# A change to a kernel

A Trainium2 kernel in raw Bass. Each change is traced through the code before it is run; then its result is given, and at the end why.

## The inputs

From the reference program:

~~~python
kernel_name = 'mk_adaln_ffn_d2_seqx_r4_a1afc7'
~~~

The reference program's inputs, by name, type and shape:

~~~text
x: float32 [32, 64, 1024]
cond_128: float32 [32, 128]
fside_S_0: float32 [64]
L0_cond_weight: float32 [64, 16, 9]
L0_cond_c_weight: float32 [64, 128]
L0_ffn_weight: float32 [1024, 1024]
L0_ffn_bias: float32 [1024]
L0_ffn_lora_A: float32 [3, 16, 1024]
L0_ffn_lora_B: float32 [3, 1024, 16]
L0_ffn_lora_start_indices: int32 [4]
L1_cond_W0: float32 [128, 128]
L1_cond_b0: float32 [128]
L1_cond_W1: float32 [128, 128]
L1_cond_b1: float32 [128]
L1_cond_W2: float32 [128, 8]
L1_cond_b2: float32 [8]
L1_cond_weight: float32 [8, 64, 64, 1]
L1_cond_bias_k: float32 [8, 64]
L1_ffn_A: float32 [64, 16, 1024]
L1_ffn_B: float32 [64, 1024, 16]
L1_ffn_Wr: float32 [64, 1024]
~~~

## The kernel

This version passes the check below. Parts that the changes do not touch are left out, as marked.

~~~python
from contextlib import ExitStack
import concourse.bass as bass
from concourse import mybir
# ... lines 4 to 9 stand in the diff
P = 128
NB, C, L = 32, 64, 1024
GROUPS = 4
GB = NB // GROUPS
NT = GB * C // P
TOK = NT * P
CG, CI, TAPS = 4, 16, 9
PH = 8
Q = L // PH
NCH = L // P
HALF = 512
KR_E, RANK, TOPK = 64, 16, 16
LORA = 3 * 16
FIRST = (("ident", 128), ("cond", 32), ("c_weight", 64), ("fside", 1), ("frow", 64), ("b0", 1), ("b1", 1), ("w2", 8), ("b2", 8))
LATER = (("mix_b", 64), ("batch_row", 32), ("adapter", 1), ("one", 1), ("mix_w", 512))
LORA_LO = 64
LORA_M = LORA_LO + LORA
# ... lines 27 to 45 left out
def adaln_ffn_kernel(nc, conv_x, x, taps, pieces, first_consts, hidden_w, later_consts, lora_a, lora_b,
                     starts, wr, expand, spread, out):
    with ExitStack() as ctx:
        def sb(name, shape, dt=F32):
            return ctx.enter_context(nc.sbuf_tensor(name, shape, dt))
        def sem(name):
            return ctx.enter_context(nc.semaphore(name))
# ... lines 53 to 55 left out
        x1 = sb("x1", [P, NT, L])
# ... lines 57 to 62 left out
        partial = sb("partial", [P, 2, HALF])
        toep = sb("toep", [P, CG, 2, P])
        ones = sb("ones", [P, P])
        cond_bc = sb("cond_bc", [P, GB, C])
        mixb_bc = sb("mixb_bc", [P, GB, C])
        agg = sb("agg", [P, NT, C])
# ... lines 69 to 76 stand in the diff
        lora_s2 = sb("lora_s2", [P, TOK], F32R)
        lora_mask = sb("lora_mask", [P, NB])
        top = sb("top", [P, NT, 16])
        left = sb("left", [P, 2, NT, KR_E])
        expd = sb("expd", [P, NT, KR_E])
        gate = sb("gate", [P, NT, KR_E])
        stat = sb("stat", [P, 3, NT])
# ... lines 84 to 88 left out
        hid = sb("hid", [P, 2, NB])
        ctx_t = sb("ctx_t", [P, GB])
        biases = sb("biases", [NB, 2, C])
        att = sb("att", [NB, 3, KC])
        attstat = sb("attstat", [NB, 3])
        att_t = sb("att_t", [P, NB])
        att_pair = sb("att_pair", [P, NB // 2, KC])
        def columns(tile, names, name):
            at = 0
            for n, w in names:
                if n == name:
                    return tile[:, at:at + w]
                at += w
        ident, cond_t, cw_t, fs, frow, b0s, b1s, w2s, b2s = (columns(consts1, FIRST, n) for n, _ in FIRST)
# ... lines 103 to 108 stand in the diff
        w1s = gate[:, 2:4, :].rearrange("p t e -> p (t e)")
        hidden_stage = gate[:, :, :].rearrange("p t e -> p (t e)")
        att_diag = expd[:, :, :].rearrange("p t e -> p (t e)").rearrange("p (b k) -> p b k", k=KC)
        reached = left[:, 0, 0:2, :].rearrange("p t e -> p (t e)").rearrange("p (n b) -> p n b", b=NB)
        count = left[:, 0, 2, :].rearrange("p (n b) -> p n b", b=NB)
        lora_b_stage = x1[:, 1, :]
        diag = x1[0:C, 2, 0:GB * C].rearrange("p (b c) -> p b c", b=GB)
        banks = [ctx.enter_context(nc.psum_tensor(f"bank{i}", [P, HALF], F32)) for i in range(8)]
# ... lines 117 to 119 left out
        s_later = sem("s_later")
        s_starts = sem("s_starts")
        s_lora_a = sem("s_lora_a")
        s_lora_b = sem("s_lora_b")
        s_wr = sem("s_wr")
        s_ones = sem("s_ones")
# ... lines 126 to 129 left out
        s_p_att = sem("s_p_att")
# ... lines 131 to 136 left out
        s_const_hi = sem("s_const_hi")
# ... lines 138 to 140 left out
        s_adapter = sem("s_adapter")
        s_const_lo = sem("s_const_lo")
# ... lines 143 to 165 left out
        s_conv = sem("s_conv")
        s_lora_h = sem("s_lora_h")
# ... lines 168 to 173 stand in the diff
        s_mix = sem("s_mix")
        s_item = sem("s_item")
# ... lines 176 to 186 left out
        s_gate_hi = sem("s_gate_hi")
        s_gates_out = sem("s_gates_out")
# ... lines 189 to 194 stand in the diff
        def step_used(eng, g, n):
            if n < 14:
# ... lines 197 to 240 left out
        def _(sp):
            def load_raw(r, piece):
                sp.dma_start(raw[:, r % RAWS, :], pieces[piece]).then_inc(s_raw[r % RAWS], 16)
# ... lines 244 to 246 left out
            def load_x(g, th, h):
                cols = slice(h * HALF, (h + 1) * HALF)
# ... lines 249 to 254 left out
            def store(g, t, h, read):
                sp.wait_ge(s_o, g * 22 + read)
                cols = slice(h * HALF, (h + 1) * HALF)
# ... lines 258 to 265 left out
            def cond_bias(g):
                sp.wait_ge(s_item, g * ITEMS + CONV0 + GB)
# ... lines 268 to 270 left out
            def mix_bias(g):
                sp.wait_ge(s_item, g * ITEMS + MIX0 + NCH)
# ... lines 273 to 275 left out
            def first_raw(n):
                sp.dma_start(raw_first(n), pieces[n]).then_inc(s_raw[n % 3], 16)
            def load_weights(unit, i):
                piece = (0, 0, 16, 16)[unit] + (0, 4, 2, 6)[i] + unit % 2
                sp.dma_start(raw_weights(unit, i), pieces[piece]).then_inc(s_comb_in[i], 16)
            def keep_weights(unit, step):
                i = (0, 1, 3, 2)[step]
                at = (0, 0, 8, 8)[unit] + 2 * step + unit % 2
                sp.wait_ge(s_comb_lo, 4 * unit + step + 1)
                sp.dma_start(kept[at, 0], kept_hi(unit, i).bitcast(F32)).then_inc(s_comb[i], 16)
                sp.dma_start(kept[at, 1], kept_lo(unit, i).bitcast(F32)).then_inc(s_comb[i], 16)
# ... lines 287 to 294 left out
            sp.dma_start(hidden_stage, hidden_w).then_inc(s_hidden_w, 16)
# ... lines 296 to 299 left out
            sp.dma_start(starts_i[:, :], starts.to_broadcast([P, 4])).then_inc(s_starts, 16)
            first_raw(1)
            sp.dma_start(consts2[:, :], later_consts).then_inc(s_later, 16)
            sp.dma_start(lora_a_raw, lora_a).then_inc(s_lora_a, 16)
            first_raw(2)
            sp.dma_start(lora_b_stage, lora_b).then_inc(s_lora_b, 16)
            sp.dma_start(wr_raw, wr).then_inc(s_wr, 16)
            def first_group():
# ... lines 308 to 314 left out
                next_raw(4)
                sp.wait_ge(s_lo, CONV0 + GB)
# ... lines 317 to 323 stand in the diff
                    for th in range(2):
                        load_x(0, th, h)
                next_raw(6)
                next_raw(7)
                sp.wait_ge(s_out_ctx, 16)
# ... lines 329 to 333 left out
                for i in range(4):
                    sp.wait_ge(s_comb_in[i], 16)
# ... lines 336 to 351 left out
                for i in range(4):
                    sp.wait_ge(s_comb_in[i], 32)
# ... lines 354 to 379 left out
            def group(g, last):
# ... lines 381 to 421 left out
                if g == 1:
                    for i in range(4):
                        sp.wait_ge(s_comb[i], 32 * 4)
# ... lines 425 to 458 left out
            for i in range(4):
                sp.wait_ge(s_stored[i], 32 * GROUPS)
        @block.gpsimd
# ... lines 462 to 471 stand in the diff
                    nonlocal step
                    ins.then_inc(s_adapter, 1)
                    step += 1
                    if wait:
                        pool.wait_ge(s_adapter, step)
                pool.wait_ge(s_later, 16)
                pool.wait_ge(s_starts, 16)
                then(pool.tensor_copy(starts_f[:, :], starts_i[:, :]))
                for n in range(4):
                    then(pool.tensor_scalar(reached[:, n, :], brow, starts_f[:, n:n + 1], None, ALU.is_ge), n == 3)
                low, high, least = count[:, 0, :], count[:, 1, :], lora_mask[:, :]
                then(pool.tensor_scalar(low, reached[:, 0, :], -1.0, 2.0, ALU.mult, ALU.add))
                then(pool.tensor_tensor(low, low, reached[:, 1, :], ALU.mult))
                then(pool.tensor_tensor(low, low, reached[:, 0, :], ALU.add))
                then(pool.tensor_tensor(high, reached[:, 3, :], low, ALU.subtract), False)
                then(pool.tensor_scalar(least, reached[:, 2, :], 3.0, None, ALU.mult))
# ... lines 488 to 494 stand in the diff
                for k in range(KC):
                    weight = att_pair[:, at, k:k + 1].to_broadcast([P, NT, C])
                    matrix = mixw[:, k:k + 1, :].to_broadcast([P, NT, C])
                    if k == 0:
                        pool.tensor_tensor(agg[:, :, :], weight, matrix, ALU.mult).then_inc(s_agg, 1)
                    else:
                        pool.tensor_tensor(agg_part[:, :, :], weight, matrix, ALU.mult).then_inc(s_agg, 1)
                        pool.wait_ge(s_agg, step + 2 * k)
                        pool.tensor_tensor(agg[:, :, :], agg[:, :, :], agg_part[:, :, :], ALU.add).then_inc(s_agg, 1)
                        pool.wait_ge(s_agg, step + 2 * k + 1)
            def onto_diagonal():
                for b in range(2):
# ... lines 507 to 522 stand in the diff
        def _(act):
            load_taps(act, 0)
            load_taps(act, 2)
            act.dma_start(consts1[:, :], first_consts).then_inc(s_first, 16)
            def split_raw(g, n):
                r = RAW_AT[n]
                raw_landed(act, g, r)
                act.activation(piece_hi[:, n % SLOTS, :], raw[:, r % RAWS, :], ACT.Copy).then_inc(s_piece_hi, 1)
            def split_hi(g, item, to, of):
                act.wait_ge(s_item, g * ITEMS + item + 1)
                act.activation(to, of, ACT.Copy).then_inc(s_hi, 1)
            def conv_hi(g, b):
                split_hi(g, CONV0 + b, u_conv(u_hi, b), u_conv(work, b))
            def sums_hi(g, at):
                for i, done in ((S1, 1), (S2, 3), (S4, 4), (S3, 4)):
                    act.wait_ge(s_sum, g * 8 - 8 + at + done)
                    of = (quarter(1, 1), quarter(0, 0), quarter(1, 0), quarter(0, 1))[i]
                    act.activation(sum_part(v_hi, i), of, ACT.Copy).then_inc(s_sum_hi, 1)
            def first_product(g, stage, to):
# ... lines 542 to 545 left out
                for s in range(2):
                    won(act, g, stage, 0, s)
# ... lines 548 to 556 stand in the diff
            def gates_exp(g):
                act.wait_ge(s_topk, 7 * g + 3)
                for t in range(NT):
                    act.activation(expd[:, t, :], left[:, 1, t, :], ACT.Exp,
                                   bias=stat[:, 0, t:t + 1]).then_inc(s_exp, 1)
            def gates_out(g, bank):
                act.wait_ge(s_gate_t, g + 1)
                act.activation(gate_t, banks[bank][0:KR_E, :], ACT.Copy).then_inc(s_gate_hi, 1)
                act.wait_ge(s_gate_hi, g + 1)
                act.dma_start(gates, gate_t).then_inc(s_gates_out, 16)
            def spread_gates(c):
                rows = gates[c * 8:(c + 1) * 8, None, :].to_broadcast([8, RANK, TOK])
                act.dma_start(gate_x[:, c % GATES, :], rows).then_inc(s_gate_x[c % GATES], 16)
# ... lines 570 to 573 left out
            def combined_hi(unit, step):
                i = (0, 1, 3, 2)[step]
                act.wait_ge(s_comb_sum, 4 * unit + step + 1)
                act.activation(kept_hi(unit, i), raw_weights(unit, i), ACT.Copy).then_inc(s_comb_hi, 1)
            def first_group():
                def hidden(n):
# ... lines 580 to 582 left out
                    act.activation(hid[:, n, :], banks[0][:, 0:NB], ACT.Gelu, bias=(b0s, b1s)[n]).then_inc(s_hid, 1)
                def spread_first():
                    act.wait_ge(s_p_ctx_bc, 1)
                    act.activation(cond_bc[:, :, :].rearrange("p b c -> p (b c)"), banks[1][:, :],
                                   ACT.Copy).then_inc(s_ctx_bc, 1)
                def biases_out(n, ready, step, done):
                    act.wait_ge(ready, step)
                    act.dma_start(spread[n:n + 1, :].rearrange("a (b c) -> (a b) c", c=C), biases[:, n, :]).then_inc(done, 16)
                def mix_bias():
                    act.wait_ge(s_out_mixb, 16)
                    act.dma_start(mixb_bc[:, :, :].rearrange("p b c -> p (b c)"),
                                  spread[1:2, 0:GB * C].to_broadcast([P, GB * C])).then_inc(s_mixb_bc, 16)
                def logits_exp():
                    act.wait_ge(s_att, 1)
# ... lines 597 to 608 stand in the diff
                    if n >= SLOTS:
                        piece_used(act, n - SLOTS)
                    act.activation(piece_hi[:, n % SLOTS, :], raw_first(n), ACT.Copy).then_inc(s_piece_hi, 1)
                hidden(0)
                spread_first()
                for b in range(GB):
# ... lines 615 to 621 left out
                    if b == 4:
                        split_first(1)
# ... lines 624 to 630 stand in the diff
                split_first(4)
# ... lines 632 to 637 stand in the diff
                    combined_hi(0, step)
                split_first(7)
# ... lines 640 to 681 left out
            def group(g, last):
# ... lines 683 to 688 left out
                        act.wait_ge(s_conv, g * GB + 1)
                        split_raw(g, 3)
# ... lines 691 to 696 stand in the diff
                next_split(15)
                for i, c in enumerate(CHUNKS):
# ... lines 699 to 731 left out
            first_group()
            for g in range(1, GROUPS):
# ... lines 734 to 740 stand in the diff
                dve.tensor_tensor(piece_lo[:, n % SLOTS, :], raw[:, r % RAWS, :],
                                  piece_hi[:, n % SLOTS, :].bitcast(F32), ALU.subtract).then_inc(s_piece_lo, 1)
            def split_lo(g, item, to, of, hi):
                dve.wait_ge(s_hi, g * ITEMS + item + 1)
                dve.tensor_tensor(to, of, hi, ALU.subtract).then_inc(s_lo, 1)
            def conv_item(b, bank):
                bias = cond_bc[:, b:b + 1, :].rearrange("p a (g o) -> p (a g) o", g=CG)
                dve.tensor_tensor(u_conv(work, b),
                                  banks[bank][:, :].rearrange("p (g j o) -> p g j o", g=CG, j=PH),
                                  bias[:, :, None, :].to_broadcast([P, CG, PH, CI]), ALU.add).then_inc(s_item, 1)
            def conv_lo(g, b):
                split_lo(g, CONV0 + b, u_conv(u_lo, b), u_conv(work, b), u_conv(u_hi, b).bitcast(F32))
            def masked(g, bank):
                dve.wait_ge(s_lora_h, g + 1)
                mask = lora_mask[0:LORA_M, bass.ds(g * GB, GB)]
                dve.tensor_tensor(lora_h[0:LORA_M, :].rearrange("p (b c) -> p b c", b=GB),
# ... lines 757 to 766 stand in the diff
            def add_partial(bank, s, done):
                dve.tensor_tensor(partial[:, s, :], partial[:, s, :], banks[bank][:, :], ALU.add).then_inc(done, 1)
            def mix_item(g, i, c, bank):
                dve.wait_ge(s_mix, g * NCH + i + 1)
                dve.tensor_tensor(work[:, c, :], banks[bank][:, :], mixb_bc[:, :, :].rearrange("p b c -> p (b c)"),
                                  ALU.add).then_inc(s_item, 1)
            def mix_lo(g, i, c):
                split_lo(g, MIX0 + i, v_lo[:, c, :], work[:, c, :], v_hi[:, c, :].bitcast(F32))
            def choose(g, bank):
                dve.wait_ge(s_score_n, g + 1)
                scores = left[:, 1, :, :]
                dve.tensor_reduce(scores.rearrange("p t e -> p (t e)"),
                                  banks[bank][:, :].rearrange("p (t a e) -> p t e a", t=NT, a=2), AX_X,
                                  ALU.add).then_inc(s_topk, 1)
# ... lines 781 to 786 left out
                dve.tensor_scalar(stat[:, 0, :], top[:, :, 0:1].rearrange("p t a -> p (t a)"), -1.0, None,
                                  ALU.mult).then_inc(s_topk, 1)
# ... lines 789 to 805 left out
                for t in range(NT):
                    last = dve.scalar_tensor_tensor(out=expd[:, t, :], in0=left[:, 1, t, :], scalar=NEG,
                                                    in1=expd[:, t, :], op0=ALU.is_equal, op1=ALU.mult,
                                                    accum_out=stat[:, 1, t:t + 1])
                last.then_inc(s_topk, 1)
                dve.wait_ge(s_topk, 7 * g + 7)
                dve.reciprocal(stat[:, 2, :], stat[:, 1, :]).then_inc(s_recip, 1)
                dve.wait_ge(s_recip, g + 1)
                for t in range(NT):
                    dve.tensor_scalar(gate[:, t, :], expd[:, t, :], stat[:, 2, t:t + 1], 2.0, ALU.mult,
                                      ALU.mult).then_inc(s_gate, 1)
            def gated(g, c, bank):
                dve.wait_ge(s_h, g * NCH + c + 1)
                dve.wait_ge(s_gate_x[c % GATES], g * (16 * NCH // GATES) + 16 * (c // GATES + 1))
                dve.tensor_tensor(work[:, c, :], banks[bank][:, :], gate_x[:, c % GATES, :], ALU.mult).then_inc(s_item, 1)
            def gated_lo(g, c):
                split_lo(g, H0 + c, u_lo[:, c, :], work[:, c, :], u_hi[:, c, :].bitcast(F32))
            def combine(unit, part=None):
                b11, b12, b21, b22 = (raw_weights(unit, i) for i in range(4))
                if part != 1:
                    for i in range(4):
                        dve.wait_ge(s_comb_in[i], 16 * (unit + 1))
                    dve.tensor_tensor(b11, b12, b11, ALU.subtract).then_inc(s_comb_sum, 1)
                    dve.tensor_tensor(b12, b22, b12, ALU.subtract).then_inc(s_comb_sum, 1)
# ... lines 830 to 832 left out
                dve.tensor_tensor(b22, b22, b11, ALU.subtract).then_inc(s_comb_sum, 1)
                dve.wait_ge(s_comb_sum, 4 * unit + 3)
                dve.tensor_tensor(b21, b21, b22, ALU.subtract).then_inc(s_comb_sum, 1)
            def combined_lo(unit, step):
                i = (0, 1, 3, 2)[step]
                dve.wait_ge(s_comb_hi, 4 * unit + step + 1)
                dve.tensor_tensor(kept_lo(unit, i), raw_weights(unit, i), kept_hi(unit, i).bitcast(F32),
                                  ALU.subtract).then_inc(s_comb_lo, 1)
            def first_group():
                def context():
                    dve.wait_ge(s_first, 16)
                    dve.wait_ge(s_p_ctx, 1)
                    dve.tensor_scalar(ctx_t[0:C, :], banks[3][0:C, 0:GB], fs[0:C], None, ALU.add).then_inc(s_ctx, 1)
                    dve.wait_ge(s_ctx, 1)
                    dve.tensor_tensor(diag, ident[0:C, None, 0:C].to_broadcast([C, GB, C]),
                                      ctx_t[0:C, :, None].to_broadcast([C, GB, C]), ALU.mult).then_inc(s_ctx, 1)
# ... lines 849 to 854 stand in the diff
                def softmax():
                    dve.wait_ge(s_att_exp, 1)
                    dve.reciprocal(attstat[:, 2:3], attstat[:, 1:2]).then_inc(s_att, 1)
                    dve.wait_ge(s_att, 2)
                    dve.tensor_scalar(att[:, 1, :], att[:, 0, :], attstat[:, 2:3], None, ALU.mult).then_inc(s_att, 1)
                    dve.wait_ge(s_att, 3)
                    dve.tensor_tensor(att_diag[0:NB], ident[0:NB, 0:NB, None].to_broadcast([NB, NB, KC]),
                                      att[:, 1, None, :].to_broadcast([NB, NB, KC]), ALU.mult).then_inc(s_mixb, 1)
                def mix_weights():
                    dve.wait_ge(s_p_att, 1)
                    dve.tensor_copy(att_t[0:KC, :], banks[6][0:KC, 0:NB]).then_inc(s_mixb, 1)
                    dve.wait_ge(s_p_att, 2)
                    both = banks[5][:, 0:NB * KC].rearrange("p (t b k) -> p t b k", b=2, k=KC)
                    dve.tensor_copy(att_pair[0:C], both[0:C, :, 0, :])
                    dve.tensor_copy(att_pair[C:P], both[C:P, :, 1, :]).then_inc(s_att, 1)
                def mix_bias():
# ... lines 871 to 877 stand in the diff
                    dve.tensor_tensor(to, of, hi.bitcast(F32), ALU.subtract).then_inc(s_const_lo, 1)
                def split_first(n):
                    dve.wait_ge(s_piece_hi, n + 1)
                    dve.tensor_tensor(piece_lo[:, n % SLOTS, :], raw_first(n),
                                      piece_hi[:, n % SLOTS, :].bitcast(F32), ALU.subtract).then_inc(s_piece_lo, 1)
                for b in range(GB):
# ... lines 884 to 888 left out
                    conv_item(b, 4 + b % 4)
                    if b:
# ... lines 891 to 896 stand in the diff
                        softmax_max()
                    if b == 6:
# ... lines 899 to 904 left out
                mix_weights()
                const_lo(1)
# ... lines 907 to 913 stand in the diff
                lora_rest(0)
                combine(0, 1)
# ... lines 916 to 920 left out
                for h in range(2):
                    for t in range(NT):
                        dve.wait_ge(s_x[2 * (t // 2) + h], 16)
                        dve.wait_ge(s_ffn, h * NT + t + 1)
                        add(banks[4 * h + t][:, :], t, h, s_f)
# ... lines 926 to 984 left out
            def group(g, last):
# ... lines 986 to 993 left out
                def sum_lo(at, i):
                    done = (1, 2, 4, 3)[i]
                    dve.wait_ge(s_sum_hi, g * 8 - 8 + at + done)
                    of = (quarter(1, 1), quarter(0, 0), quarter(1, 0), quarter(0, 1))[i]
# ... lines 998 to 1160 left out
        def _(pe):
            pe.wait_ge(s_ones, 1)
            for _ in range(WARM_UP):
                pe.matmul(banks[7][:, 0:P], ones[:, :], ones[:, :], start=True, stop=True)
            def product(to, left_hi, left_lo, right_hi, right_lo, first, last):
                pe.matmul(to, left_hi, right_hi, start=first, stop=False)
                pe.matmul(to, left_hi, right_lo, start=False, stop=False)
                return pe.matmul(to, left_lo, right_hi, start=False, stop=last)
            def split_done(g, item):
                pe.wait_ge(s_lo, g * ITEMS + item + 1)
            def columns_piece(n, c):
                return (piece_hi[:, n % SLOTS, c * HALF:(c + 1) * HALF], piece_lo[:, n % SLOTS, c * HALF:(c + 1) * HALF])
            def conv(b, bank, cg):
                for h in range(2):
                    mm = pe.matmul(banks[bank][:, cg * P:(cg + 1) * P], conv_in[:, b, cg, h:h + Q],
                                   toep[:, cg, 1 - h, :], start=(h == 0), stop=(h == 1))
                return mm
            def lora_first(g, bank):
                for k in range(NCH):
                    for part in (u_hi, u_lo):
# ... lines 1181 to 1191 stand in the diff
                    mm = pe.matmul(banks[bank][:, t * P:(t + 1) * P], x1[:, t, c * P:(c + 1) * P],
                                   blockdiag[:, t, :], start=True, stop=True)
                mm.then_inc(s_mix, 1)
            def score(g, i, c, bank):
                split_done(g, MIX0 + i)
                pe.matmul(banks[bank][:, :], wr_r[:, c, :], v_hi[:, c, :], start=(i == 0), stop=False)
                mm = pe.matmul(banks[bank][:, :], wr_r[:, c, :], v_lo[:, c, :], start=False, stop=(i == NCH - 1))
                if i == NCH - 1:
                    mm.then_inc(s_score, 1)
            def h_part(c, n, bank, ks, order):
                for k in ks:
                    cols = slice(k * P, (k + 1) * P)
                    mm = product(banks[bank][:, :], piece_hi[:, n % SLOTS, cols], piece_lo[:, n % SLOTS, cols],
# ... lines 1205 to 1218 left out
            def first_group():
                def context():
                    pe.wait_ge(s_first, 16)
                    pe.matmul(banks[3][0:C, 0:GB], cw_t, cond_t[:, 0:GB], start=True, stop=True).then_inc(s_p_ctx, 1)
# ... lines 1223 to 1239 left out
                def mix_weights():
                    pe.wait_ge(s_mixb, 1)
                    pe.wait_ge(s_item, CONV0 + 7)
                    pe.transpose(banks[6][0:KC, 0:NB], att[:, 1, :], ident[0:NB, 0:NB]).then_inc(s_p_att, 1)
                    pe.matmul(banks[5][:, 0:NB * KC], ones[0:NB, :], att_diag[0:NB].rearrange("p b k -> p (b k)"),
                              start=True, stop=True).then_inc(s_p_att, 1)
                def mix_bias():
                    pe.wait_ge(s_mixb, 2)
                    pe.wait_ge(s_later, 16)
                    pe.wait_ge(s_item, CONV0 + 5)
                    pe.matmul(banks[4][0:NB, 0:C], att_t[0:KC, :], mixb[0:KC, :], start=True, stop=True).then_inc(s_p_att, 1)
                def piece_ready(n):
                    pe.wait_ge(s_piece_lo, n + 1)
                def ffn_piece(n):
                    h, j = n // 4, n % 4
                    piece_ready(n)
# ... lines 1256 to 1261 stand in the diff
                                         u_lo[:, k, t * P:(t + 1) * P], *columns_piece(n, c), k == 0, False)
# ... lines 1263 to 1276 stand in the diff
                        piece_ready(8 + c)
                        if c == 7:
# ... lines 1279 to 1312 left out
                pe.wait_ge(s_const_lo, 1)
                lora_first(0, 4)
                ffn_piece(3)
                pe.wait_ge(s_lora_masked, 1)
                for n in range(4, 8):
                    ffn_piece(n)
                for i in range(NCH + LAG):
                    if i < NCH:
                        if i == 0:
                            pe.wait_ge(s_bd, 2)
# ... lines 1323 to 1357 left out
            def group(g):
# ... lines 1359 to 1399 left out
                split_done(g, CONV0 + 7)
                pe.wait_ge(s_o, g * 22)
# ... lines 1402 to 1429 stand in the diff
                    if c >= 6 and ks[0] == 0:
                        pe.wait_ge(s_item, g * ITEMS + H0 + c - 5)
                    h_part(c, 14 + c, H_BANKS[c], ks, CHUNKS if c == 0 else range(NCH))
                for i in range(NCH + LAG):
                    if i < NCH:
                        if i == 0:
                            pe.wait_ge(s_bd, 2 * g + 2)
# ... lines 1437 to 1476 left out
def kernel(x, cond_128, fside_S_0, L0_cond_weight, L0_cond_c_weight, L0_ffn_weight, L0_ffn_bias,
# ... lines 1478 to 1492 left out
    rows = np.arange(P)
    adapter = (rows % LORA_LO) // RANK
    def side_by_side(names, parts):
        for (name, width), part in zip(names, parts, strict=True):
# ... lines 1497 to 1533 left out
~~~

## The check

Each version is built for the chip and then run in the instruction-level simulator with its race detector on. The run must end, and the outputs must be finite and agree with the reference within bounds. A version can fail by a data race, a semaphore race, a deadlock, NaN or inf, wrong values, a read of memory that it has not written, or a refusal by the build. The simulator fills memory that was never written with NaN and refuses most reads of bytes that still belong to an earlier tile.

## Change 1, to the kernel above

~~~diff
--- before.py
+++ after.py
@@ -4,6 +4,7 @@
 F32 = mybir.dt.float32
 F32R = mybir.dt.float32r
 I32 = mybir.dt.int32
+U32 = mybir.dt.uint32
 ALU = mybir.AluOpType
 ACT = mybir.ActivationFunctionType
 AX_X = mybir.AxisListType.X
@@ -69,8 +70,8 @@
         agg_part = sb("agg_part", [P, NT, C])
         blockdiag = sb("blockdiag", [P, NT, P])
         lora_a_r = sb("lora_a_r", [P, PH, LORA_M], F32R)
-        lora_m1 = sb("lora_m1", [P, L], F32R)
-        lora_m2 = sb("lora_m2", [P, L], F32R)
+        lora_m = sb("lora_m", [P, 4, HALF], F32R)
+        lora_row = sb("lora_row", [P, NB // 2], U32)
         wr_r = sb("wr_r", [P, NCH, P], F32R)
         small = sb("small", [P, TOK])
         lora_s1 = sb("lora_s1", [P, TOK], F32R)
@@ -103,6 +104,9 @@
         mixb, brow, acol, ecol, mixw = (columns(consts2, LATER, n) for n, _ in LATER)
         mixw = mixw.rearrange("p (k c) -> p k c", c=C)
         lora_h, score_t, gate_t = small, small, small[0:KR_E, :]
+        place = ones[:, :]
+        place_r = place.bitcast(F32R)
+        lora_m1, lora_m2 = (lora_m[:, 2 * n:2 * n + 2, :].rearrange("p s n -> p (s n)") for n in range(2))
         lora_a_raw = small[:, 0:PH * LORA].rearrange("p (k m) -> p k m", m=LORA)
         wr_raw = blockdiag[:, :, :].rearrange("p t n -> p (t n)").rearrange("p (k m) -> p k m", m=KR_E)
         w0s = gate[:, 0:2, :].rearrange("p t e -> p (t e)")
@@ -168,6 +172,13 @@
         s_lora_masked = sem("s_lora_masked")
         s_lora_s = sem("s_lora_s")
         s_lora_lo = sem("s_lora_lo")
+        s_lora_rest = sem("s_lora_rest")
+        s_lora_placed = sem("s_lora_placed")
+        s_lora_rows = sem("s_lora_rows")
+        s_gather = [sem(f"s_gather{slot}") for slot in range(4)]
+        s_row = sem("s_row")
+        s_rows = sem("s_rows")
+        s_place = sem("s_place")
         s_ffn = sem("s_ffn")
         s_fin = sem("s_fin")
         s_bd = sem("s_bd")
@@ -189,6 +200,7 @@
         s_gate_x = [sem(f"s_gate_x{n}") for n in range(GATES)]
         s_h = sem("s_h")
         gates = nc.dram_tensor("gates", (KR_E, TOK), F32, kind="Internal").ap()
+        lora_rows = nc.dram_tensor("lora_rows", (2, 160, HALF), F32, kind="Internal").ap()
         kept = nc.dram_tensor("kept", (16, 2, P, L), F32, kind="Internal").ap()
         def raw_landed(eng, g, r):
             eng.wait_ge(s_raw[r % RAWS], g * (16 * 10) + 16 * (r // RAWS - 1))
@@ -317,7 +329,7 @@
                 for i in range(4):
                     load_weights(0, i)
                 next_raw(5)
-                sp.wait_ge(s_const_hi, 4)
+                sp.wait_ge(s_const_hi, 3)
                 sp.wait_ge(s_const_lo, 3)
                 sp.wait_ge(s_p_ctx_bc, 1)
                 for h in range(2):
@@ -462,10 +474,7 @@
         def _(pool):
             pool.memset(ones[:, :], 1.0).then_inc(s_ones, 1)
             pool.memset(lora_a_r[:, :, :].bitcast(F32), 0.0).then_inc(s_ones, 1)
-            pool.memset(lora_s2[:, :].bitcast(F32), 0.0).then_inc(s_ones, 1)
-            pool.wait_ge(s_ones, 3)
-            pool.memset(lora_s2[96:P, :].bitcast(F32), 1.0).then_inc(s_ones, 1)
-            pool.wait_ge(s_ones, 4)
+            pool.memset(lora_s1[:, :].bitcast(F32), 0.0).then_inc(s_ones, 1)
             def adapters():
                 step = 0
                 def then(ins, wait=True):
@@ -488,7 +497,61 @@
                 then(pool.tensor_tensor(high, high, reached[:, 2, :], ALU.mult))
                 then(pool.tensor_tensor(high, high, least, ALU.add))
                 then(pool.tensor_tensor(high, high, low, ALU.add))
-                then(pool.tensor_scalar(lora_mask[:, :], high, 2.0, acol, ALU.subtract, ALU.is_equal))
+                then(pool.tensor_scalar(lora_mask[:, :], high, 2.0, acol, ALU.subtract, ALU.is_equal), False)
+                least_row, quarter_row, row = (stat[:, 1, n:n + 1] for n in range(3))
+                then(pool.tensor_scalar(low, high, 2.0, 0.0, ALU.subtract, ALU.max), False)
+                then(pool.tensor_scalar(least_row, acol, 3.0, 2.0, ALU.is_ge, ALU.mult), False)
+                then(pool.tensor_scalar(quarter_row, acol, 2.0, 32.0, ALU.is_ge, ALU.mult))
+                pool.wait_ge(s_row, 1)
+                then(pool.tensor_tensor(row, quarter_row, stat[:, 0, 0:1], ALU.add), False)
+                then(pool.tensor_scalar(low, low, least_row, 48.0, ALU.max, ALU.mult))
+                then(pool.tensor_scalar(low, low, row, None, ALU.add))
+                for b in range(2):
+                    rows = slice(b * C, (b + 1) * C)
+                    then(pool.tensor_copy(lora_row[rows, :], low[rows, :].rearrange("p (t b) -> p t b", b=2)[:, :, b]))
+            def placement():
+                first, second = agg_part[:, 0, 0:RANK], agg_part[:, 0, RANK:2 * RANK]
+                halves = place_r[:, :].rearrange("p (b j) -> p b j", b=2)
+                pool.wait_ge(s_p_att, 2)
+                pool.memset(place[:, :], 0.0).then_inc(s_place, 1)
+                pool.tensor_tensor(first, ident[:, 0:RANK], ident[:, RANK:2 * RANK], ALU.add).then_inc(s_place, 1)
+                pool.tensor_tensor(second, ident[:, LORA_LO:LORA_LO + RANK],
+                                   ident[:, LORA_LO + RANK:LORA_LO + 2 * RANK], ALU.add).then_inc(s_place, 1)
+                pool.wait_ge(s_place, 3)
+                for n in range(2):
+                    pool.tensor_tensor(halves[:, :, n * RANK:(n + 1) * RANK],
+                                       first[:, None, :].to_broadcast([P, 2, RANK]),
+                                       ident[:, None, 2 * RANK:3 * RANK].to_broadcast([P, 2, RANK]),
+                                       ALU.add).then_inc(s_place, 1)
+                pool.tensor_tensor(halves[:, :, 2 * RANK:3 * RANK], second[:, None, :].to_broadcast([P, 2, RANK]),
+                                   ident[:, None, LORA_LO + 2 * RANK:LORA_M].to_broadcast([P, 2, RANK]),
+                                   ALU.add).then_inc(s_place, 1)
+                pool.tensor_copy(halves[:, :, LORA:LORA + 2],
+                                 ident[:, None, LORA:LORA + 1].to_broadcast([P, 2, 2])).then_inc(s_place, 1)
+                pool.wait_ge(s_place, 7)
+            def store_rows():
+                pool.wait_ge(s_const_hi, 2)
+                pool.wait_ge(s_const_lo, 2)
+                for h in range(2):
+                    cols = slice(h * HALF, (h + 1) * HALF)
+                    by_adapter = lora_rows[h, 0:3 * LORA, :].rearrange("(a j) n -> a j n", a=3)
+                    for part, rows in ((0, lora_m1[0:LORA, cols]), (1, lora_m2[LORA_LO:LORA_M, cols]),
+                                       (2, lora_m1[0:LORA, cols])):
+                        pool.dma_start(by_adapter[:, part * RANK:(part + 1) * RANK, :],
+                                       rows.bitcast(F32)).then_inc(s_rows, 16)
+                    pool.dma_start(lora_rows[h, 3 * LORA:3 * LORA + 1, :],
+                                   lora_m1[LORA:LORA + 1, cols].bitcast(F32)).then_inc(s_rows, 16)
+                    pool.dma_start(lora_rows[h, 3 * LORA + 1:3 * LORA + 2, :],
+                                   lora_m2[LORA_M:LORA_M + 1, cols].bitcast(F32)).then_inc(s_rows, 16)
+                    pool.dma_start(lora_rows[h, 3 * LORA + 2:3 * LORA + RANK, :],
+                                   lora_m1[LORA + 1:LORA + RANK - 1, cols].bitcast(F32)).then_inc(s_rows, 16)
+                pool.wait_ge(s_rows, 16 * 12)
+            def gather(g, h, t, slot):
+                at = g * NT + t
+                pool.indirect_dma_start(lora_m[:, slot, :].bitcast(F32), None,
+                                        lora_rows.rearrange("h r n -> (h r) n"),
+                                        bass.IndirectOffsetOnAxis(ap=lora_row[:, at:at + 1], axis=0),
+                                        element_offset=h * 160 * HALF).then_inc(s_gather[slot], 16)
             def mix_weights(g):
                 at = slice(g * NT, (g + 1) * NT)
                 step = g * (2 * KC - 1)
@@ -507,16 +570,33 @@
                     rows = slice(b * C, (b + 1) * C)
                     pool.tensor_copy(blockdiag[rows, :, rows], agg[rows, :, :]).then_inc(s_bd, 1)
             adapters()
+            store_rows()
+            for t in range(NT):
+                gather(0, 0, t, (t + 2) % 4)
+            placement()
             pool.wait_ge(s_att, 4)
             mix_weights(0)
             pool.wait_ge(s_const_lo, 3)
             pool.memset(blockdiag[:, :, :], 0.0).then_inc(s_ones, 1)
-            pool.wait_ge(s_ones, 5)
+            pool.wait_ge(s_ones, 4)
             for g in range(GROUPS):
                 pool.wait_ge(s_conv, g * GB + 1)
                 onto_diagonal()
+                if g == 0:
+                    pool.wait_ge(s_ffn, 4)
+                    for t in range(NT):
+                        gather(0, 1, t, t)
+                    pool.wait_ge(s_ffn, 8)
+                else:
+                    for pair in range(2):
+                        pool.wait_ge(s_ffn, g * 8 + 2 * pair + 2)
+                        for s in range(2):
+                            gather(g, 1 - pair, 2 + s, 2 * pair + s)
                 if g < GROUPS - 1:
-                    pool.wait_ge(s_ffn, g * 8 + 1)
+                    for pair in range(2):
+                        pool.wait_ge(s_ffn, g * 8 + 2 * pair + 6)
+                        for s in range(2):
+                            gather(g + 1, 1 - pair, s, 2 * pair + s)
                     pool.wait_ge(s_bd, 2 * g + 2)
                     mix_weights(g + 1)
         @block.scalar
@@ -548,9 +628,15 @@
                     act.activation(partial[:, s, :], banks[to[s]][:, :], ACT.Copy).then_inc(s_partial, 1)
             def lora_parts(g):
                 act.wait_ge(s_lora_masked, g + 1)
-                act.activation(lora_s1[0:LORA_M, :], lora_h[0:LORA_M, :], ACT.Identity,
-                               bias=ecol[0:LORA_M, 0:1]).then_inc(s_lora_s, 1)
-                act.activation(lora_s2[LORA_LO:LORA_M, :], lora_h[0:LORA, :], ACT.Copy).then_inc(s_lora_s, 1)
+                act.activation(lora_s2[0:LORA_LO, :], lora_h[0:LORA_LO, :], ACT.Identity,
+                               bias=ecol[0:LORA_LO, 0:1]).then_inc(s_lora_s, 1)
+            def lora_placed(g, bank):
+                act.wait_ge(s_lora_placed, g + 1)
+                for b in range(2):
+                    rows = slice(b * C, (b + 1) * C)
+                    of = banks[bank][rows, :].rearrange("p (t b c) -> p t b c", b=2, c=C)[:, :, b, :]
+                    act.activation(lora_s1[rows, :].rearrange("p (t b c) -> p t b c", b=2, c=C)[:, :, b, :], of,
+                                   ACT.Copy).then_inc(s_lora_rows, 1)
             def score_out(g, bank):
                 act.wait_ge(s_score, g + 1)
                 act.activation(score_t[:, :], banks[bank][:, :], ACT.Copy).then_inc(s_score_t, 1)
@@ -597,12 +683,11 @@
                     act.activation(att[:, 0, :], banks[2][0:NB, 0:KC], ACT.Exp, bias=attstat[:, 0:1],
                                    accum_out=attstat[:, 1:2]).then_inc(s_att_exp, 1)
                 def const_hi(n):
-                    if n != 2:
-                        act.wait_ge((s_lora_a, s_lora_b, None, s_wr)[n], 16)
+                    act.wait_ge((s_lora_a, s_lora_b, s_wr)[n], 16)
                     if n == 0:
-                        act.wait_ge(s_ones, 4)
-                    to, of = ((lora_a_r[:, :, 0:LORA], lora_a_raw), (lora_m1[:, :], lora_b_stage),
-                              (lora_m2[0:LORA_LO, :], x1[0:LORA_LO, 1, :]), (wr_r[:, :, 0:KR_E], wr_raw))[n]
+                        act.wait_ge(s_ones, 3)
+                    to, of = ((lora_a_r[:, :, 0:LORA], lora_a_raw), (lora_m1, lora_b_stage),
+                              (wr_r[:, :, 0:KR_E], wr_raw))[n]
                     act.activation(to, of, ACT.Copy).then_inc(s_const_hi, 1)
                 def split_first(n):
                     act.wait_ge(s_raw[n % 3], 16 * (n // 3 + 1))
@@ -624,7 +709,7 @@
                     if b == 5:
                         const_hi(0)
                         logits_exp()
-                for n in range(1, 4):
+                for n in range(1, 3):
                     const_hi(n)
                 split_first(2)
                 split_first(3)
@@ -632,6 +717,7 @@
                 biases_out(1, s_mixb, 3, s_out_mixb)
                 mix_bias()
                 lora_parts(0)
+                lora_placed(0, 5)
                 split_first(5)
                 split_first(6)
                 for step in range(4):
@@ -691,6 +777,7 @@
                 first_product(g, 0, (4, 5))
                 sums_hi(g, 0)
                 lora_parts(g)
+                lora_placed(g, 0)
                 next_split(8)
                 next_split(9)
                 next_split(14)
@@ -734,7 +821,7 @@
                 group(g, g == GROUPS - 1)
         @block.vector
         def _(dve):
-            dve.wait_ge(s_ones, 4)
+            dve.wait_ge(s_ones, 3)
             def split_raw(g, n):
                 r = RAW_AT[n]
                 dve.wait_ge(s_piece_hi, g * RAWS_G + (5 + r))
@@ -757,10 +844,14 @@
                                   banks[bank][0:LORA_M, :].rearrange("p (b c) -> p b c", b=GB),
                                   mask[:, :, None].to_broadcast([LORA_M, GB, C]), ALU.mult).then_inc(s_lora_masked, 1)
             def lora_rest(g):
-                dve.wait_ge(s_lora_s, 2 * g + 1)
+                dve.wait_ge(s_lora_s, g + 1)
                 dve.wait_ge(s_lora_masked, g + 1)
-                dve.tensor_tensor(lora_s2[0:LORA, :], lora_h[0:LORA, :], lora_s1[0:LORA, :].bitcast(F32),
-                                  ALU.subtract).then_inc(s_lora_lo, 1)
+                rest = left[LORA_LO:LORA_M].rearrange("p a t e -> p (a t e)")
+                dve.tensor_tensor(rest, lora_h[0:LORA, :], lora_s2[0:LORA, :].bitcast(F32),
+                                  ALU.subtract).then_inc(s_lora_rest, 1)
+                dve.wait_ge(s_lora_rest, g + 1)
+                dve.tensor_tensor(lora_s2[LORA_LO:LORA_M, :], lora_h[LORA_LO:LORA_M, :], rest,
+                                  ALU.add).then_inc(s_lora_lo, 1)
             def add(of, t, h, done):
                 half = x1[:, t, h * HALF:(h + 1) * HALF]
                 dve.tensor_tensor(half, half, of, ALU.add).then_inc(done, 1)
@@ -849,6 +940,12 @@
                 def rest_of_context():
                     dve.wait_ge(s_p_ctx, 2)
                     dve.tensor_copy(biases[:, 0, :], banks[2][0:NB, 0:C]).then_inc(s_ctx, 1)
+                def row_numbers():
+                    dve.wait_ge(s_later, 16)
+                    dve.scalar_tensor_tensor(out=left[:, 1, 0:2, :].rearrange("p t e -> p (t e)").rearrange(
+                        "p (n b) -> p n b", b=NB), in0=ident.rearrange("p (n b) -> p n b", b=NB), scalar=1.0,
+                        in1=brow[:, None, :].to_broadcast([P, P // NB, NB]), op0=ALU.mult, op1=ALU.mult,
+                        accum_out=stat[:, 0, 0:1]).then_inc(s_row, 1)
                 def softmax_max():
                     dve.wait_ge(s_p_logit, 1)
                     dve.tensor_reduce(attstat[:, 0:1], banks[2][0:NB, 0:KC], AX_X, ALU.max, negate=True).then_inc(s_att, 1)
@@ -871,7 +968,7 @@
                     dve.wait_ge(s_p_att, 3)
                     dve.tensor_copy(biases[:, 1, :], banks[4][0:NB, 0:C]).then_inc(s_mixb, 1)
                 def const_lo(n):
-                    dve.wait_ge(s_const_hi, (1, 2, 4)[n])
+                    dve.wait_ge(s_const_hi, n + 1)
                     to, of, hi = ((lora_a_r[:, :, LORA_LO:LORA_M], lora_a_raw, lora_a_r[:, :, 0:LORA]),
                                   (lora_m2[LORA_LO:P, :], x1[LORA_LO:P, 1, :], lora_m1[LORA_LO:P, :]),
                                   (wr_r[:, :, KR_E:P], wr_raw, wr_r[:, :, 0:KR_E]))[n]
@@ -891,6 +988,7 @@
                         conv_lo(0, b - 1)
                     if b == 1:
                         rest_of_context()
+                        row_numbers()
                     if b == 4:
                         split_first(0)
                     if b == 5:
@@ -907,7 +1005,7 @@
                 const_lo(2)
                 split_first(3)
                 mix_bias()
-                dve.wait_ge(s_adapter, 14)
+                dve.wait_ge(s_adapter, 22)
                 split_first(4)
                 combine(0, 0)
                 masked(0, 4)
@@ -1181,11 +1279,13 @@
                         mm = pe.matmul(banks[bank][0:LORA_M, :], lora_a_r[:, k, :], part[:, k, :],
                                        start=(k == 0 and part is u_hi), stop=(k == NCH - 1 and part is u_lo))
                 mm.then_inc(s_lora_h, 1)
-            def lora_second(h, t, bank, start):
-                pe.matmul(banks[bank][:, :], lora_s1[0:LORA_M, t * P:(t + 1) * P],
-                          lora_m1[0:LORA_M, h * HALF:(h + 1) * HALF], start=start, stop=False)
-                pe.matmul(banks[bank][:, :], lora_s2[0:LORA_M + 1, t * P:(t + 1) * P],
-                          lora_m2[0:LORA_M + 1, h * HALF:(h + 1) * HALF], start=False,
+            def lora_place(g, bank):
+                pe.wait_ge(s_lora_lo, g + 1)
+                pe.matmul(banks[bank][:, :], place_r[0:LORA_M, :], lora_s2[0:LORA_M, :], start=True,
+                          stop=True).then_inc(s_lora_placed, 1)
+            def lora_second(gathered, t, slot, bank, start):
+                pe.wait_ge(s_gather[slot], gathered)
+                pe.matmul(banks[bank][:, :], lora_s1[:, t * P:(t + 1) * P], lora_m[:, slot, :], start=start,
                           stop=True).then_inc(s_ffn, 1)
             def mix(c, bank):
                 for t in range(NT):
@@ -1256,6 +1356,9 @@
                     for t in range(NT):
                         if n == 0:
                             split_done(0, CONV0 + 2 * t + 1)
+                        if n == 3 and t == NT - 1:
+                            pe.wait_ge(s_place, 7)
+                            lora_place(0, 5)
                         for c in range(2):
                             k = 2 * j + c
                             mm = product(banks[4 * h + t][:, :], u_hi[:, k, t * P:(t + 1) * P],
@@ -1263,14 +1366,11 @@
                         if t == NT - 1:
                             mm.then_inc(s_piece_used, 1)
                         if n == 7:
-                            lora_second(1, t, 4 + t, False)
+                            lora_second(32, t, t, 4 + t, False)
                     if n == 3:
-                        pe.wait_ge(s_lora_s, 2)
-                        pe.wait_ge(s_lora_lo, 1)
-                        pe.wait_ge(s_const_hi, 3)
-                        pe.wait_ge(s_const_lo, 2)
+                        pe.wait_ge(s_lora_rows, 2)
                         for t in range(NT):
-                            lora_second(0, t, t, False)
+                            lora_second(16, t, (t + 2) % 4, t, False)
                 order = tuple(range(NCH))
                 def h_of(c, ks):
                     if ks[0] == 0:
@@ -1402,28 +1502,27 @@
                 lora_first(g, 0)
                 sum_ready(1)
                 winograd(4, (2, 3), v_hi, v_lo, sum_of(S1), True)
+                lora_place(g, 0)
                 sum_ready(2)
                 pe.wait_ge(s_partial, g * 4 - 2)
                 winograd(6, (4, 5), v_hi, v_lo, sum_of(S2), True)
                 sum_ready(3)
-                pe.wait_ge(s_lora_masked, g + 1)
+                pe.wait_ge(s_lora_rows, 2 * g + 2)
                 winograd(8, (1, 0), v_hi, v_lo, sum_of(S4), False)
-                pe.wait_ge(s_lora_s, 2 * g + 2)
-                pe.wait_ge(s_lora_lo, g + 1)
-                for s in range(2):
-                    lora_second(1, s, 1 - s, False)
+                for s in range(2):
+                    lora_second(g * 32 + 16, s, s, 1 - s, False)
                 sum_ready(4)
                 pe.wait_ge(s_f, g * 24 + 6)
                 winograd(10, (2, 3), v_hi, v_lo, sum_of(S3), True)
                 for s in range(2):
-                    lora_second(0, s, 6 + s, False)
+                    lora_second(g * 32 + 16, s, 2 + s, 6 + s, False)
                 pe.wait_ge(s_f, g * 24 + 8)
                 for s in range(2):
-                    lora_second(1, 2 + s, 4 + s, True)
+                    lora_second(g * 32 + 32, 2 + s, s, 4 + s, True)
                 pe.wait_ge(s_f, g * 24 + 12)
                 winograd(12, (1, 0), u_hi, u_lo, block_of(1, 1), False)
                 for s in range(2):
-                    lora_second(0, 2 + s, 1 - s, False)
+                    lora_second(g * 32 + 32, 2 + s, 2 + s, 1 - s, False)
                 def h_of(c, ks):
                     if ks[0] == 0 and c:
                         raw_ready(14 + c)
~~~

### Trace

1. The diff in order.
   - A `U32` name. `lora_m1` and `lora_m2` become views of `lora_m` `[P,4,HALF]` (slots 0-1 and 2-3). `lora_row` `[P,16]` is new. `place` and `place_r` alias `ones`.
   - Ten semaphores and a DRAM tensor `lora_rows` (2,160,512). SP's wait on `s_const_hi` drops from 4 to 3.
   - Pool: `lora_s1` is zeroed instead of `lora_s2`. `adapters` computes row numbers; `placement`, `store_rows` and `gather` are new; the group loop gathers.
   - Act: `lora_parts` writes `lora_s2[0:64]`. `lora_placed` copies bank 5 or bank 0 into `lora_s1`. `const_hi` has three steps.
   - DVE: `lora_rest` uses `left[64:112]` as scratch. `row_numbers` is new, and the adapter wait is 22.
   - PE: `lora_place`, and `lora_second` as one matmul on a slot.

2. Space: `lora_m` is 4*512*4 = 8192 bytes per partition, equal to the two tiles of 4096 it replaces. `lora_row` adds 64 bytes. Ten semaphores are added, and the full count is not printed.

3. Does `s_adapter` reach exactly 22? One copy, four `reached`, three `low`, `high`, `least`, three on `high` and the mask make 14. Then `low` 15, `least_row` 16, `quarter_row` 17, `row` 18, `low` 19 and 20, two copies 21 and 22. Steps without their own wait are covered by the next wait before their data is read: `least_row` and `low` by 17, `row` by 19. The Trainium skill, in the GPSIMD page, says consecutive Pool instructions are no barrier between cores. These reads stay on their own partitions and are waited on anyway. The count agrees.

4. Row numbers. `row_numbers` sums `ident * brow`, giving p%32 if `brow` holds 0..31, and `quarter_row` adds 32 where `acol >= 2`, giving p%64. The lines that fill `acol` and `brow` are left out; `adapter = (rows % LORA_LO) // RANK` supports this reading. The adapter is `high - 2`, at most 2, clamped at 0. For p%64 = 5 and adapter 1 the row is 48+5 = 53. For p%64 = 50 the maximum with 2 gives 96+50 = 146. The largest is 96+63 = 159, inside 160. Unadapted batches use row set 0, but their mask is zero.

5. What does `store_rows` read? Rows 0..143 take `lora_m1[0:48]`, `lora_m2[64:112]` and `lora_m1[0:48]` per adapter. Row 144 takes `lora_m1[48]`, row 145 `lora_m2[112]`, rows 146..159 `lora_m1[49:63]`, 14 rows for 14. `const_hi(1)` writes all of `lora_m1`, and `const_lo(1)` writes `lora_m2[64:128]`. The unwritten `lora_m2[0:64]` is not read. The waits for 2 and 2 cover both writers. Six DMAs per half give 12, and the full 192 is awaited before a gather overwrites the slots. That also clears `const_lo(1)`'s reads of `lora_m1`.

6. Shapes: a `[48,512]` source against a `[3,16,512]` destination. Both walk 48 rows in order. `spread_gates` likewise sends `[8,16,512]` into 128 rows, so unequal ranks with equal counts can be accepted by the builder.

7. Placement. The memset of `place` is dangerous if `ones` still has readers. The warm-up matmuls precede `mix_weights` on PE, whose `ones[0:NB]` matmul is the second `s_p_att`, and Pool waits for 2. Later uses in omitted PE lines cannot be excluded; none is printed. The increments are 3+2+1+1 = 7. In each half of 64 columns, columns 0..15 and 16..31 sum rows j, 16+j, 32+j; columns 32..47 sum 64+j, 80+j, 96+j; 48 and 49 take row 48; the rest stay zero. Gathered rows hold high, low, high, then bias high and bias low, so the products are hi*hi, hi*lo, lo*hi and the bias. The mathematics matches the old pair.

8. Does `lora_place` read unwritten rows? It reads `lora_s2[0:112]`: 0..63 from Act, 64..111 from DVE. Both are complete when `s_lora_lo` rises, since DVE waits for `s_lora_s`. The DVE pairs start together at 0, then together at 64, and `s_lora_rest` orders the read of `rest`. The Trainium skill's Vector page names such a wait as one cure for a stale same-engine read after write.

9. Scratch in `left`. In group 0 Pool's `reached` and `count` are finished at `s_adapter` 22, before `masked`. In later groups Act's `gates_exp` of the previous group read `left`; DVE consumed `expd` for that group before its reciprocal. The exact `s_exp` wait is in omitted lines.

10. `lora_s1`: each half writes only its 64 columns of each t, the other columns keeping the Pool zero. Act passed `s_ones` 3, which is now the `lora_s1` memset. Two increments per group match `2 * g + 2`. PE reads of group g-1 precede `lora_place(g)`, so the rewrite is ordered.

11. PSUM. In group 0 bank 5 was last read by the `att_pair` copies, ahead of `lora_rest` on DVE's FIFO. PE next writes bank 5 at n=4, after `s_lora_rows` 2. In group g bank 0 passes from `masked` through `s_lora_lo` to `lora_place`, then Act. `winograd(8, (1, 0))` follows the wait on `2 * g + 2`. No open accumulation group is seen in those banks at the time.

12. Gather slots. Group 0, half 0: slots 2,3,0,1, each to 16; PE waits 16 with `(t + 2) % 4`. After `s_ffn` 4, half 1 refills to 32. `s_ffn` 8, awaited before the pair loop, releases slots 0,1 and 2,3; both reach 48 = 1*32+16. Group 1: `s_ffn` 10 and 12 admit the fills to 64. PE uses h=1 t=0,1; h=0 t=0,1; h=1 t=2,3; h=0 t=2,3, the same order as the gathers. Values 14 and 16 release group 2. Group 3 ends at 128 = 3*32+32, with no extra gather. Each slot has its own semaphore and one DMA in flight, as the DMA page asks.

13. Could Act and PE block? At n=3, t=3 PE needs `s_place` 7 and `s_lora_lo` 1. Pool gets there after `const_lo(1)`, which needs PE's attention work and Act's `const_hi(1)`. Act has issued split 3 and reached `lora_parts(0)` without needing piece 3 to be released, given a slot count above one. Act then waits for the placement, which PE supplies. In group g, `lora_place` follows `winograd(4)`, while Act's following splits start at 8, so pieces 4 and 5 do not wait on it. DVE's `lora_rest(g)` position is in omitted lines; no printed line puts it behind `winograd(6)`.

14. Does Pool's later `mix_weights(g + 1)` starve anyone? It now starts after `s_ffn` 8g+8, and PE needs `s_bd` only in the next group's mix. No cycle appears.

15. Forecast. The riskiest new access is a gather overwriting a slot PE may read; the paired `s_ffn` thresholds close it. The remaining risk lies in the omitted DVE order and any late reader of `ones`. A pass is expected.

Verdict before the run: it passes the check (chance of passing: 80 in 100).

### Result

The version failed with a data race.

~~~text
RaceCondition: Serialization hazard (Pool instruction with Q7 core 4 reading SBUF partitions 64-79 then Pool instruction with Q7 core 0 reading SBUF partitions 64-79): the earlier instruction completes at semaphore $182 >= 16 and engine Pool has only waited for $182 >= 0 when the current instruction issues; two Q7 cores both reading, or both writing, the same 16 SBUF partitions at the same time can corrupt data and hang the Pool engine (seen on trn2 hardware). Make the Pool engine wait for the earlier instruction's completion before it issues the current one.
Earlier instruction:
I-644 :  PL DMACopy out=[dt.float32@lora_m_set+1024:[[2048, 128], [1, 512]]] in=[dt.float32@lora_rows_set:[[512, 320], [1, 512]], dt.uint32@lora_row_set:[[16, 128], [1, 1]], R[Pool_last_index_642]] queue=qPoolDynamic mode=Copy oob_is_err=True cce_op=AluOpType.bypass single_packet=False ant_dge_precooked=False  update:S[s_gather2]+=16
Current instruction:
I-699 :  PL TensorCopy out=[dt.float32@blockdiag_set+32832:[[512, 64], [128, 4], [1, 64]]] in=[dt.float32@agg_set+16384:[[256, 64], [1, 256]]]  update:S[s_bd]++1
~~~

## Trying a fix

The earlier instruction is `gather(0, 0, 0, 2)`: offset 1024 is slot 2, and `s_gather2` goes to 16. Its index operand `lora_row` starts at partition 0, so core 4 reads 64-79. The current instruction is the second copy of `onto_diagonal`, whose `agg[rows, :, :]` starts at 64, so core 0 reads 64-79. Pool waited for `s_conv`, never for a gather. The change's `gather` calls set this off. Later groups repeat it: before group g each slot stands at g*32+16. The reverse order is open too: the gathers after `onto_diagonal` are held only by `s_ffn`, and group 0's `s_ffn` 4 precedes PE's wait for `s_bd`. Pool must await all four slots before the copies, and `s_bd` before the next gathers. Waiting at the copies leaves the aligned work in `placement` and `mix_weights` free to overlap.

~~~diff
--- before.py
+++ after.py
@@ -582,5 +582,8 @@
             for g in range(GROUPS):
                 pool.wait_ge(s_conv, g * GB + 1)
+                for slot in range(4):
+                    pool.wait_ge(s_gather[slot], g * 32 + 16)
                 onto_diagonal()
+                pool.wait_ge(s_bd, 2 * g + 2)
                 if g == 0:
                     pool.wait_ge(s_ffn, 4)
@@ -598,5 +601,4 @@
                         for s in range(2):
                             gather(g + 1, 1 - pair, s, 2 * pair + s)
-                    pool.wait_ge(s_bd, 2 * g + 2)
                     mix_weights(g + 1)
         @block.scalar
~~~

Each slot holds 16, 48, 80 and 112 before the copies of groups 0 to 3, exactly the awaited values, and all those gathers are already issued. The early `s_bd` wait counts Pool's own two copies, so neither wait can form a cycle. Later increments follow the waits in Pool's order. No space or semaphore is added. The remaining risk is a fault that the first one hid, such as a late reader of `ones` or the left-out DVE order. Chance of passing: 82 in 100.

The patched version passed the check.

The message reports only a gather followed by the copy; the reverse order is read from the code. The passing run has both orders closed together; neither hunk was tested alone, and the patched version was not run on a chip. The new waits are completion waits by Pool, so they cure the fault. What is given up is overlap: gathers no longer run beside the copies, and the b = 0 copy, which starts at partition 0, is held too although only the b = 1 copy needs it. All of the change's work stays.

## Why change 1 failed

The rule comes from the message: two Q7 cores must not both read, or both write, the same 16 partitions at once. Pool cores are counted from the operand's start partition. The hazard is real on trn2, with corruption or a hang possible; this version's chip behaviour is not run. The kernel before the change has the same copy but no gather; its `s_agg`, `s_ones` and `s_bd` waits separate it from the other Pool compute instructions, except the b = 0 copy just before it, which touches only partitions 0-63.

The trace in hindsight. Step 12 checked the gathers only as writes to slots: "Each slot has its own semaphore and one DMA in flight". It never set them beside the Pool instructions issued while they were in flight. Step 15 repeated that view, naming the slot overwrite as the riskiest access. It placed the remaining risk in the omitted DVE order and a late reader of `ones`, but the fault lay in printed Pool code.

Step 3 said of the adapter steps "These reads stay on their own partitions". Core by core, that does not hold for the second `lora_row` copy, whose operands start at 64 while `low` was computed from start 0. Pool's waits for `s_adapter` 20 and 21 protect its read of `low`; without a wait that covers the write of `low`, Pool's program order would not. Noticing this would have exposed the changing core map.

The printed code showed the rest: `lora_row[:, at:at + 1]` spans 128 partitions, `rows = slice(b * C, (b + 1) * C)` starts at 64 for b = 1, and every printed wait on `s_gather` in the failing version belongs to PE. The reverse order was visible too: the `s_bd` wait stood after the group's gathers. The patched version moves it before them.

To carry over. When a change adds an indirect DMA on the Pool queue, list the Pool compute instructions before and after it whose operands start at another partition, so that a different core reads 16 partitions that the DMA's cores also read, or writes 16 that they also write. For each, find a wait or an explicit drain by Pool, before the later one is issued, that can pass only once the earlier one has completed. This holds even when both only read and touch different tensors.
